# A change to a kernel

A Trainium2 kernel in raw Bass. Each change is traced through the code before it is run; then its result is given, and at the end why.

## The kernel

This version passes the check below. Parts that the changes do not touch are left out, as marked.

~~~python
from contextlib import ExitStack
from dataclasses import dataclass
from typing import Callable
import numpy as np
import concourse.bass as bass
from concourse import mybir
ALU = mybir.AluOpType
ACT = mybir.ActivationFunctionType
AX = mybir.AxisListType
F32 = mybir.dt.float32
F32R = mybir.dt.float32r
BF16 = mybir.dt.bfloat16
I32 = mybir.dt.int32
B, S, D = 32, 128, 128
H, HD = 16, 8
# ... lines 16 to 35 left out
    def batch(self, mul, add=0):
# ... lines 37 to 39 left out
    def group(self, mul, add=0):
# ... lines 41 to 43 left out
    def turn(self, mul, add=0, ahead=0):
# ... lines 45 to 51 left out
def need(engine, semaphore, value):
    if isinstance(value, int) and value <= 0:
        return
    engine.wait_ge(semaphore, value)
# ... lines 56 to 82 left out
class Stage:
# ... lines 84 to 88 left out
    def keep(self, label):
        self.semaphores.kept.append(self.semaphores.nc.alloc_semaphore(f"{self.name}_{label}"))
        return self.semaphores.kept[-1]
# ... lines 92 to 128 left out
class Prepare:
# ... lines 130 to 146 left out
    def load(self, engine, step, of_steps, pieces, loaded):
        each = -(-len(pieces) // of_steps)
        for staging, source in pieces[step * each:(step + 1) * each]:
            engine.dma_start(staging, source).then_inc(loaded, 16)
    def spread_bias(self, engine, by_rel_stored):
        source, by_rel_dram, _ = self.by_rel
        copies = KVH * S // D
        engine.dma_start(by_rel_dram.ap().rearrange("h (p i) r -> (h p) i r", i=copies), source[:].unsqueeze(1).to_broadcast([D, copies, RELS])).then_inc(by_rel_stored, 16)
    def load_bias(self, sp, by_rel_stored, bias_loaded):
        _, by_rel_dram, bias = self.by_rel
        sp.wait_ge(by_rel_stored, 16)
        for h in range(KVH):
            sp.dma_start(bias[:, h % 2, h // 2, :], bass.AP(by_rel_dram, h * S * RELS + S - 1, [[RELS - 1, S], [1, S]])).then_inc(bias_loaded, 16)
# ... lines 160 to 171 left out
    def fold(self, nc, pool, i, folds_loaded, fold_step):
        staging, _, halves, total, factor = self.folds[i]
# ... lines 174 to 181 left out
        nc.gpsimd.tensor_scalar(total[:], halves[:, 0, :], factor, 0.0, ALU.mult, ALU.add).then_inc(fold_step, 1)
class Norm:
    SLOTS = 8
    def __init__(self, nc, ctx):
        def sb(label, shape):
            return ctx.enter_context(nc.sbuf_tensor(label, shape, F32))
# ... lines 188 to 202 left out
        ring, these, plain = slice(slot, slot + n), bass.ds(batch, n), slice(0, n)
# ... lines 204 to 216 left out
def row(x_sb, batch):
    return x_sb[:, bass.ds(batch, 1), :].rearrange("s a d -> s (a d)")
class Opening:
    PIECES = (0, 4, 8, 16, 24, 32)
    def __init__(self, nc, sem, ctx, a, x_sb, norm, ident, identb, by_rel):
        def sb(label, shape, dt=F32):
            return ctx.enter_context(nc.sbuf_tensor(f"load_{label}", shape, dt))
        self.a, self.x_sb, self.norm, self.ident, self.identb, self.by_rel = a, x_sb, norm, ident, identb, by_rel
# ... lines 225 to 239 left out
    def load_x(self, sp, i):
        these = self.batches(i)
        part = slice(these.start, these.stop)
        sp.dma_start(self.x_sb[:, part, :], self.a["x"][part].rearrange("b s d -> s b d")).then_inc(self.x_loaded[i], 16)
# ... lines 244 to 262 left out
        these = self.batches(i)
# ... lines 264 to 274 left out
    def fold_table(self, nc, dve):
# ... lines 276 to 280 left out
        nc.vector.tensor_scalar(self.table_mean[:], self.table_mean[:], 1.0 / REP, None, ALU.mult).then_inc(self.fold_step, 1)
# ... lines 282 to 287 left out
def head_attention(nc, sem, name, x_sb, norm, ident, identb, QK, layers, mask, scale, prepare, opening, make_lead, staging, make_follow, handed):
    with ExitStack() as ctx:
# ... lines 290 to 301 left out
        NL = len(layers)
# ... lines 303 to 326 left out
        if masked:
            mask_in = sb("mask_in", [S, 2, S], I32)
            keep = sb("keep", [S, 2, S])
# ... lines 330 to 336 left out
        loaded, qk_loaded = [sem(f"loaded{i}") for i in range(NL)], [sem(f"qk_loaded{i}") for i in range(NL)]
# ... lines 338 to 352 left out
        qk_stored = [sem.keep(f"qk_stored{p}") for p in range(2)]
# ... lines 354 to 413 left out
        def load_vo_weights(engine, i):
            w = layers[i][0]
            for dst, src in ((wv, w["v"]), (wo, w["o"]), (bv, w["bv"]), (bo, w["bo"])):
                engine.dma_start(dst[i][:], src).then_inc(loaded[i], 16)
        def sp_program(sp):
# ... lines 419 to 429 left out
            if masked:
                sp.dma_start(mask_in[:, 0, :], mask[0]).then_inc(loaded[0], 16)
                sp.dma_start(mask_in[:, 1, :], mask[1]).then_inc(loaded[0], 16)
# ... lines 433 to 435 left out
            def emit(t):
# ... lines 437 to 444 left out
                if t.has(-2 * LA, 2 * NG_ALL - 1 - 2 * LA):
# ... lines 446 to 453 left out
                    row = 0
                    for lo, hi in WINDOWS:
                        n = (hi - lo) * HD
                        source = bass.AP(qk_dram[p], half * HH * GT, [[H * GT, n], [(PARTS + lo) * D * GT, 2], [1, HH * GT]])
                        sp.dma_start(QK[p][half * BASE + row:half * BASE + row + n].rearrange("r c h t -> r c (h t)"), source).then_inc(qk_placed[p], 16)
                        row += n
                to = layer_of(t, FA + 1)
                if kv_src[to] is not None and t.k % 2 == 0 and t.has(-2 * FA, 2 * NG_ALL - 4 - 2 * FA):
# ... lines 462 to 466 left out
                    sp.dma_start(kvT[p][:], kv_src[to][:, bass.ds(t.group(GT, (FA + 1 - to * NG) * GT), GT)]).then_inc(kv_loaded[p], 16)
# ... lines 468 to 479 left out
        def pool_program(pool):
# ... lines 481 to 503 left out
                    def did(ins):
                        nonlocal a
                        a += 1
                        ins.then_inc(split_step, 1)
                        pool.wait_ge(split_step, t.group(SPLITS, FA * SPLITS + a))
                        apart(pool, t, turns_pool)
# ... lines 510 to 521 left out
            def emit(t):
# ... lines 523 to 525 left out
                if not even and t.has(1 - 2 * FA, 2 * NG_ALL - 1 - 2 * FA):
                    split(t)
                    of = layer_of(t, FA)
                    if t.k == 2 * (of * NG - FA) + 1:
                        pool.wait_ge(loaded[of], 16 * LOADS)
                    pool.wait_ge(xn_ready, t.group(1, FA + 1))
                    xg = x_sb[:, bass.ds(t.group(G, (FA - of * NG) * G), G), :]
                    nc.gpsimd.tensor_tensor(xg, xg, bo[of][:].unsqueeze(1).to_broadcast([S, G, D]), ALU.add).then_inc(x_biased, 1)
# ... lines 534 to 553 left out
        def dve_program(dve):
# ... lines 555 to 559 left out
            def read_masks():
                nc.vector.memset(ones[:], 1.0).then_inc(mask_step, 1)
                dve.wait_ge(loaded[0], 16 * LOADS)
                nc.vector.tensor_scalar(keep[:], mask_in[:], 0.0, None, ALU.not_equal).then_inc(mask_step, 1)
                dve.wait_ge(mask_step, 2)
                nc.vector.tensor_reduce(row_any[:], keep[:, 0, :], AX.X, ALU.max).then_inc(mask_step, 1)
            def make_drops():
# ... lines 567 to 569 left out
                nc.vector.tensor_scalar(keep[:], keep[:], -1.0, 1e30, ALU.add, ALU.mult).then_inc(mask_step, 1)
                dve.wait_ge(mask_step, 6)
                nc.vector.tensor_scalar(drop_q[:], keep[:, 0, :], row_any[:, 0:1], None, ALU.mult).then_inc(mask_step, 1)
                nc.vector.tensor_tensor(drop_k[:], keep[:, 1, :], any_all[:], ALU.mult).then_inc(mask_step, 1)
                dve.wait_ge(mask_step, 8)
            def normalise(t):
# ... lines 576 to 583 left out
                for j in range(G):
                    last = norm.normalise(nc, xn[:, j, :], x_sb, t.group(G, (FA + 1 - layer_of(t, FA + 1) * NG) * G + j))
# ... lines 586 to 594 left out
            def emit(t):
# ... lines 596 to 600 left out
                if t.has(2, NB_ALL + 1):
                    dve.wait_ge(y_made, t.batch(1, -1))
                    dve.wait_ge(x_biased, t.group(1, 0))
                    xb = row(x_sb, t.batch(1, -2 - layer_at(t, -2) * B))
                    nc.vector.tensor_tensor(xb, ps_out[:, 1, :], xb, ALU.add).then_inc(x_done, 1)
                maxima(t, 2)
                if t.has(1, NB_ALL):
# ... lines 608 to 611 left out
                    nc.vector.tensor_tensor(o_tok[:], o_spread[:, :, 0:HD], recip[:].unsqueeze(2).to_broadcast([S, H, HD]), ALU.mult).then_inc(o_ready, 1)
# ... lines 613 to 619 left out
                if t.has(2, NB_ALL + 1):
                    dve.wait_ge(x_done, t.batch(1, -1))
                    apart(dve, t, turns_dve)
                    norm.take_stats(nc, x_sb, (t.k - 2) % norm.SLOTS, t.batch(1, -2 - layer_at(t, -2) * B)).then_inc(stats_taken, 1)
# ... lines 624 to 652 left out
        def act_program(act):
# ... lines 654 to 656 left out
            def exp_unit(t, u):
# ... lines 658 to 660 left out
                nc.scalar.activation(E[:, half, heads.start:heads.stop, :], ps_exp[:, u % 2, :].rearrange("k (h q) -> k h q", h=HU), ACT.Exp,
                                     scale=scale).then_inc(exp_done, 1)
            def emit(t):
# ... lines 664 to 687 left out
                if t.k % 2 == 1 and t.has(1 - 2 * FA, 2 * NG_ALL - 1 - 2 * FA):
# ... lines 689 to 692 left out
                    nc.scalar.activation(qk_full[:, 0, :], ps_qk[:, 0, :], ACT.Identity, bias=bq[layer_of(t, FA)][:, 0:1]).then_inc(qk_ready, 1)
                    nc.scalar.activation(qk_full[:, 1, :], ps_qk[:, 1, :], ACT.Identity, bias=bk[layer_of(t, FA)][:, 0:1]).then_inc(qk_ready, 1)
# ... lines 695 to 702 left out
                if prev:
                    of = layer_at(t, -1)
                    if t.k == of * B + 1:
                        act.wait_ge(loaded[of], 16 * LOADS)
                    act.wait_ge(oT_made, t.batch(1, 0))
                    need(act, y_made, t.batch(1, -1))
                    nc.scalar.activation(oT[:], ps_out[:, 0, :], ACT.Identity, bias=bv[of][:, 0:1]).then_inc(oT_ready, 1)
# ... lines 710 to 733 left out
        def pe_program(pe):
            if opening is not None:
                pe.wait_ge(opening.ident_step, 3)
            def count_masks():
                pe.wait_ge(mask_step, 3)
                nc.tensor.matmul(ps_xv[:, 0, 0:S], ones[:], keep[:, 1, :], start=True, stop=True).then_inc(mask_step, 1)
# ... lines 740 to 750 left out
            def scores(t, u):
# ... lines 752 to 762 left out
                if masked and with_max:
                    nc.tensor.matmul(ps_max[:, u % 2, :].rearrange("q (h k) -> q h k", h=HU), identb[:],
                                     drop_q[:].unsqueeze(1).to_broadcast([S, HU, S]), start=True, stop=False, skip_group_check=True)
                if masked and with_exp:
                    nc.tensor.matmul(ps_exp[:, u % 2, :].rearrange("k (h q) -> k h q", h=HU), identb[:],
                                     drop_k[:].unsqueeze(1).to_broadcast([S, HU, S]), start=True, stop=False, skip_group_check=True)
# ... lines 769 to 814 left out
            def project_v(t):
                p, of = slot(t, VA), layer_of(t, VA)
                if t.k == 2 * (of * NG - VA):
                    pe.wait_ge(loaded[of], 16 * LOADS)
# ... lines 819 to 907 left out
def shared_heads(nc, sem, name, x_sb, norm, ident, folded, bias, ctx, bank_scores, bank_pT_v, bank_o, bank_xy, bank_k, bank_q):
    def sb(label, shape, dt=F32, side="left"):
        return ctx.enter_context(nc.sbuf_tensor(f"{name}_{label}", shape, dt, side=side))
# ... lines 911 to 951 left out
    def normalise(t):
        need(dve, xT_made, t.group(1, FG + 1))
        for j in range(G):
            last = norm.normalise(nc, xn[:, j, :], x_sb, t.group(G, (FG + 1) * G + j))
        last.then_inc(xn_ready, 1)
    def dve_step(t):
        even = t.k % 2 == 0
        if t.has(-1, B - 2):
# ... lines 960 to 963 left out
            nc.vector.tensor_tensor(probs[:], E[:], recip[:].unsqueeze(2).to_broadcast([S, KVH, S]), ALU.mult).then_inc(probs_ready, 1)
# ... lines 965 to 977 left out
        if t.has(0, B - 1):
            dve.wait_ge(y_made, t.batch(1, 1))
            xb = row(x_sb, t.batch(1, 0))
            nc.vector.tensor_tensor(xb, ps_xy[:, GT:GT + D], xb, ALU.add).then_inc(x_done, 1)
        if t.has(1, B):
            dve.wait_ge(x_done, t.batch(1, 0))
            apart(dve, t, turns_dve)
            norm.take_stats(nc, x_sb, (t.k - 1) % norm.SLOTS, t.batch(1, -1)).then_inc(stats_taken, 1)
# ... lines 986 to 1023 left out
    def pe_step(t):
# ... lines 1025 to 1059 left out
        if front:
            pe.wait_ge(xT_ready, t.group(1, FG + 1))
            need(pe, qk_ready, t.group(2, 2 * FG))
            for weight, dst in ((wq, ps_q), (wk, ps_k)):
                for j in range(2):
                    last = nc.tensor.matmul(dst[:, j, :], weight[:, j * 128:(j + 1) * 128], xnT[par(t, 2 * FG)][:], start=True, stop=True)
# ... lines 1066 to 1101 left out
MG = 4
# ... lines 1103 to 1112 left out
    def uses(self, mul, add=0):
# ... lines 1114 to 1142 left out
def experts(nc, sem, name, x_sb, norm, ident, QK, w, small, matrices, layer, out, ctx, normed, over):
# ... lines 1144 to 1156 left out
    total = sb("total", [S, B])
    best = sb("best", [S, 2, B])
# ... lines 1159 to 1165 left out
    def load_share(sp, p, group):
        sp.dma_start(share[p][:].rearrange("f e b t -> f (e b t)").unsqueeze(1),
                     cT_dram[bass.ds(group, 1), 0:rows, :, :].rearrange("g e b t -> g (e b t)").partition_broadcast(128)
# ... lines 1169 to 1182 left out
    def psum(label, shape):
        return ctx.enter_context(nc.psum_tensor(f"{name}_{label}", shape, F32))
# ... lines 1185 to 1217 left out
    SECOND = {"logits": (0, 2), "squash": (0, 4), "find0": (0, 6), "mark0": (0, 8), "find1": (0, 9), "mark1": (0, 11), "write": (0, 12),
              "turn": (0, 14), "keep": (0, 15)} if sigmoid_top2 else {
              "logits": (0, 2), "squash": (0, 4), "find0": (0, 7), "mark0": (1, 0), "find1": (1, 2), "mark1": (1, 4), "write": (1, 5),
              "turn": (1, 7), "keep": (1, 8)}
# ... lines 1222 to 1238 left out
    def sp_rest(sp):
# ... lines 1240 to 1244 left out
        for these, semaphore in ((slice(0, HEAD_ROWS), share_head), (slice(HEAD_ROWS, rows), share_loaded[0])):
            sp.dma_start(share[0][:, these].rearrange("f e b t -> f (e b t)").unsqueeze(1),
                         cT_dram[0:1, these, :, :].rearrange("g e b t -> g (e b t)").partition_broadcast(128)).then_inc(semaphore, 16)
        def emit(t):
# ... lines 1249 to 1258 left out
            if is_last and t.has(1, NMG):
                sp.wait_ge(x_added, t.batch(1, 1))
                apart(sp, t, turns_sp)
                these = bass.ds(t.batch(MG, -MG), MG)
                sp.dma_start(out[these].rearrange("b s d -> s b d"), x_sb[:, these, :]).then_inc(x_stored, 16)
# ... lines 1264 to 1266 left out
    def pool_front(pool, t):
        if t.k == -1:
            pool.sem_inc(xl_ready, 1)
        if t.has(0, NMG - 1):
            pool.wait_ge(xh_ready, t.batch(1, 2))
            tokens = bass.ds(t.batch(MT), MT)
            nc.gpsimd.tensor_tensor(xl[:, tokens], xnT[t.k % 2], xh[:, tokens].bitcast(F32), ALU.subtract).then_inc(xl_ready, 1)
    def pool_rest(pool):
        pool_front(pool, Turn(None, NMG - 1))
        over(pool)
        def emit(t):
            for c, (row, up) in enumerate(chunks):
                if not is_last and c in NORM_C and t.has(2, NMG + 1):
                    step = NORM_C.index(c)
# ... lines 1281 to 1287 left out
                if c in both:
                    if c == both[0]:
                        if t.k == 0 and t.reg is None and row < HEAD_ROWS:
# ... lines 1291 to 1293 left out
                    if t.k == 0 and t.reg is None and row == HEAD_ROWS:
# ... lines 1295 to 1297 left out
                    nc.gpsimd.tensor_tensor(as_group(shared_out[c % 2][:]), as_group(act_out[b][:]), share[t.k % 2][:, row, :, :],
                                            ALU.mult).then_inc(weighted, 1)
# ... lines 1300 to 1304 left out
    def dve_front(dve, t):
        if t.has(-1, NMG - 2):
            normed(dve, t.k + 1)
            need(dve, xT_made, t.batch(1, 0))
            for j in range(MG):
                last = norm.normalise(nc, xn[(t.k + 1) % 2][:, j, :], x_sb, t.batch(MG, MG + j))
            last.then_inc(xn_ready, 1)
    step = 0
    def did(ins):
        nonlocal step
        step += 1
        ins.then_inc(route_step, 1)
        nc.vector.wait_ge(route_step, step)
    def per_token(v):
        return v.unsqueeze(2).to_broadcast([S, B // 2, EXP])
    def route_logits(dve, h):
        these = half_of(h, B)
        dve.wait_ge(logits_made, 1 + (h + 1) * NMG // 2)
        did(nc.vector.tensor_tensor(logits[:, these], ps_logits[:, these], router_bias[:].unsqueeze(1).to_broadcast([S, B // 2, SLOTS]), ALU.add))
        if sigmoid_top2:
            dve.sem_inc(squashed, 1)
        else:
            did(nc.vector.tensor_reduce(total[:, these], logits[:, these, 0:EXP], AX.X, ALU.max))
            nc.vector.tensor_tensor(others[:, these], logits[:, these, 0:EXP], per_token(total[:, these]), ALU.subtract).then_inc(squashed, 1)
    def route_weigh(dve, h):
        these, gate = half_of(h, B), combine[:, half_of(h, NMG), EXP, :]
        dve.wait_ge(squashed, 2 * h + 2)
        if not sigmoid_top2:
            did(nc.vector.tensor_scalar(gate, gate, 1.0, None, ALU.add))
            did(nc.vector.reciprocal(gate, gate))
            did(nc.vector.tensor_reduce(total[:, these], probs[:, these], AX.X, ALU.add))
            did(nc.vector.reciprocal(total[:, these], total[:, these]))
            did(nc.vector.tensor_tensor(probs[:, these], probs[:, these], per_token(total[:, these]), ALU.mult))
    def route_find(dve, h, choice):
        these = half_of(h, B)
        source, top = (probs, others)[choice][:, these], best[:, choice, these]
        did(nc.vector.tensor_reduce(top, source, AX.X, ALU.max))
        did(nc.vector.tensor_tensor(hit[:, these], source, per_token(top), ALU.is_equal))
        did(nc.vector.tensor_tensor(hit[:, these], hit[:, these], rank[:].unsqueeze(1).to_broadcast([S, B // 2, EXP]), ALU.mult))
    def route_mark(dve, h, choice):
        these = half_of(h, B)
        mark = chosen[:, choice, these]
        did(nc.vector.tensor_reduce(place[:, these], hit[:, these], AX.X, ALU.max))
        did(nc.vector.tensor_tensor(mark, hit[:, these], per_token(place[:, these]), ALU.is_equal))
        if choice == 0:
            did(nc.vector.tensor_tensor(others[:, these], probs[:, these], mark, ALU.subtract))
            did(nc.vector.tensor_tensor(others[:, these], others[:, these], mark, ALU.subtract))
    def route_write(dve, h):
        these, groups = half_of(h, B), half_of(h, NMG)
        by_expert = combine[:, groups, 0:EXP, :].rearrange("s g e b -> s g b e")
        weight = probs[:, these].rearrange("s (g b) e -> s g b e", b=MG)
        did(nc.vector.tensor_tensor(hit[:, these], chosen[:, 0, these], chosen[:, 1, these], ALU.add))
        if sigmoid_top2:
            did(nc.vector.tensor_tensor(probs[:, these], probs[:, these], hit[:, these], ALU.mult))
            did(nc.vector.tensor_tensor(total[:, these], best[:, 0, these], best[:, 1, these], ALU.add))
            did(nc.vector.reciprocal(total[:, these], total[:, these]))
            factor = total[:, these].rearrange("s (g b) -> s g b", b=MG).unsqueeze(3).to_broadcast([S, NMG // 2, MG, EXP])
        else:
            factor = hit[:, these].rearrange("s (g b) e -> s g b e", b=MG)
        nc.vector.tensor_tensor(by_expert, weight, factor, ALU.mult).then_inc(combined, 1)
# ... lines 1365 to 1377 left out
    def dve_rest(dve):
# ... lines 1379 to 1394 left out
        def make_hidden(t, c):
            row, up = chunks[c]
# ... lines 1397 to 1402 left out
            if row is None or c in both:
# ... lines 1404 to 1408 left out
                nc.vector.tensor_tensor(hidden[b][:], (shared_out[c % 2] if c in both else act_out[b])[:],
                                        ps_up[:, (t.k * n_up + up_at[c]) % UPS, :], ALU.mult).then_inc(hidden_ready, 1)
            else:
# ... lines 1412 to 1416 left out
                if t.k == 0 and t.reg is None and row == HEAD_ROWS:
                    dve.wait_ge(share_loaded[0], 16)
                dve.wait_ge(act_ready, t.batch(C, c + 1))
                nc.vector.tensor_tensor(as_group(hidden[b][:]), as_group(act_out[b][:]), share[t.k % 2][:, row, :, :],
                                        ALU.mult).then_inc(hidden_ready, 1)
# ... lines 1422 to 1427 left out
        def emit(t):
            now, prev = t.has(0, NMG - 1), t.has(1, NMG)
            for c in range(C):
# ... lines 1431 to 1436 left out
                if prev and c == ADD_C:
                    dve.wait_ge(y_turned, t.batch(1, 1))
                    nc.vector.tensor_tensor(x_sb[:, bass.ds(t.batch(MG, -MG), MG), :], ps_tok[:], x_sb[:, bass.ds(t.batch(MG, -MG), MG), :],
                                            ALU.add).then_inc(x_added, 1)
                if not is_last and prev and c == ADD_C + 1:
                    dve.wait_ge(x_added, t.batch(1, 1))
                    apart(dve, t, turns_dve)
                    for j in range(MG):
                        last = norm.take_stats(nc, x_sb, (t.k - 1) % 2 * MG + j, t.batch(MG, j - MG))
# ... lines 1446 to 1456 left out
    def act_front(act, t):
# ... lines 1458 to 1460 left out
        if t.has(0, NMG - 1):
# ... lines 1462 to 1465 left out
            nc.scalar.copy(xh[:, bass.ds(t.batch(MT), MT)], ps_xT[:, t.k % 2, :]).then_inc(xh_ready, 1)
    def route_squash(act, h):
        these = half_of(h, B)
# ... lines 1469 to 1472 left out
        else:
            nc.scalar.activation(probs[:, these], others[:, these], ACT.Exp)
            nc.scalar.activation(combine[:, half_of(h, NMG), EXP, :], logits[:, these, EXP].rearrange("s (g b) -> s g b", b=MG), ACT.Exp,
                                 scale=-1.0).then_inc(squashed, 1)
# ... lines 1477 to 1481 left out
    def act_rest(act):
# ... lines 1483 to 1500 left out
        def emit(t):
            now, prev = t.has(0, NMG - 1), t.has(1, NMG)
            for c in range(C):
# ... lines 1504 to 1515 left out
                if second(t, c, "keep"):
                    keep_combine(act, 1)
        pair_steps(act, emit, FIRST, LOOP_FROM, LOOP_TO, LAST)
    def pe_front(pe, t):
# ... lines 1520 to 1530 left out
        if t.has(1, NMG):
# ... lines 1532 to 1534 left out
            for j in range(MG):
                last = nc.tensor.matmul(ps_logits[:, bass.ds(t.batch(MG, j - MG), 1), :].rearrange("s a e -> s (a e)"),
                                        xnT[(t.k - 1) % 2][:, j * S:(j + 1) * S], router[:], start=True, stop=True)
            last.then_inc(logits_made, 1)
    def pe_rest(pe):
# ... lines 1540 to 1545 left out
        def first_products(t, c, group):
            k = (t.k + group) * C + c
            tokens_hi, tokens_lo = (v[:, bass.ds(t.batch(MT, group * MT), MT)] for v in (xh, xl))
# ... lines 1549 to 1604 left out
W = S
HALF_B = B // 2
CLEARS = 13
PER_HALF = (HALF_B * S * 2 + EXP * (W - 1)) // W
COUNTS = 16
F = 256
def sparse_experts(nc, sem, name, x_sb, norm, ident, QK, w, small, matrices, ctx, normed, over, blank, ahead):
    def sb(label, shape, dt=F32, stack=ctx):
        return stack.enter_context(nc.sbuf_tensor(f"{name}_{label}", shape, dt))
    def psum(label, shape):
        return ctx.enter_context(nc.psum_tensor(f"{name}_{label}", shape, F32))
# ... lines 1616 to 1624 left out
    total, place, best = sb("total", [S, B]), sb("place", [S, B]), sb("best", [S, 2, B])
    many = sb("many", [S, 2, HALF_B + 1, EXP], BF16)
    tables = sb("tables", [S, COUNTS + EXP * EXP + PER_HALF + S])
    before, ones = sb("before", [S, S], BF16), sb("ones", [S, S], BF16)
# ... lines 1629 to 1637 left out
    where = sb("where", [S, HALF_B, EXP])
    slot = sb("slot", [S, 2, HALF_B])
    index = sb("index", [S, 2, B], I32)
    weight = sb("weight", [S, 2, B])
# ... lines 1642 to 1652 left out
    GATHERS = 8
    gathered = [sb(f"gathered{p}", [S, D]) for p in range(GATHERS)]
    stats, moments, var_eps = sb("stats", [S, B, 6]), sb("moments", [S, B, 2]), sb("var_eps", [S, B])
    xs_dram = [nc.dram_tensor(f"{name}_xs_dram{h}", (PER_HALF * W, D), F32).ap() for h in range(2)]
    y_dram = [nc.dram_tensor(f"{name}_y_dram{h}", (PER_HALF * W, D), F32).ap() for h in range(2)]
# ... lines 1658 to 1664 left out
    ps_where = [ps_xT[:, h, 0:(HALF_B + 1) * EXP].rearrange("s (b e) -> s b e", e=EXP) for h in range(2)]
    small_loaded, preset, blanked, cleared = sem("small_loaded"), sem("preset"), sem("blanked"), sem("cleared")
    xn_ready, xT_made, xnT_ready, xh_ready, xl_ready = sem("xn_ready"), sem("xT_made"), sem("xnT_ready"), sem("xh_ready"), sem("xl_ready")
    logits_made, route_step, squashed, marked = sem("logits_made"), sem("route_step"), sem("squashed"), sem("marked")
    counted, placed, mapped = sem("counted"), sem("placed"), sem("mapped")
    scattered = [[sem.keep(f"scattered{h}_{choice}") for choice in range(2)] for h in range(2)]
    xs_loaded = [sem(f"xs_loaded{p}") for p in range(RING)]
    rT_made, rh_ready, rl_ready = sem("rT_made"), sem("rh_ready"), sem("rl_ready")
# ... lines 1673 to 1679 stand in the diff
    UNITS_ALL = B + ROUTED
    TURN_IN, LAG, TURN_H = 5, 3, 1
    FIRST, LAST = -LAG, UNITS_ALL
    SECOND = {"logits": 0, "squash": 1, "find0": 3, "mark0": 4, "find1": 5, "mark1": 6, "count": 7, "place": 8, "map": 10}
    MIX_FROM, MIX_EACH = SHARED + PER_HALF + 6, 2
    LEAD_UNIT, LEAD_ALONE, LEAD_MIX = UNITS_ALL - 13, -3, -2
# ... lines 1686 to 1691 left out
    def unit_of(b):
        return b if b < SHARED else b + ROUTED
# ... lines 1694 to 1715 left out
    def sp_clear(sp, i):
# ... lines 1717 to 1719 left out
        for dram in xs_dram:
            to = dram.rearrange("(p r) d -> p (r d)", p=S).rearrange("p (k n) -> p k n", n=n)
            sp.dma_start(to[:, 2 * i:2 * i + 2, :], blank.unsqueeze(1).to_broadcast([S, 2, n])).then_inc(cleared, 16)
    def sp_rest(sp):
        over(sp)
        for u in range(SHARED - 8, UNITS_ALL + 1):
            n = u + 8
            if exists(n) and routed(n):
                for choice in range(2):
                    sp.wait_ge(scattered[half_of(n)][choice], 16 * HALF_B)
# ... lines 1730 to 1732 left out
            if exists(n) and routed(n):
                sp.wait_ge(y_out, n + 1)
                sp.dma_start(rows_of(y_dram, n), y_sb[n % RING][:]).then_inc(y_stored[n % RING], 16)
    def pool_front(pool, t):
        if t.k == -1:
            pool.sem_inc(xl_ready, 1)
        if t.has(0, NMG - 1):
            pool.wait_ge(xh_ready, t.batch(1, 2))
            tokens = bass.ds(t.batch(MT), MT)
            nc.gpsimd.tensor_tensor(xl[:, tokens], xnT[t.k % 2][:], xh[:, tokens].bitcast(F32), ALU.subtract).then_inc(xl_ready, 1)
    def pool_rest(pool):
# ... lines 1744 to 1749 left out
        for h in range(2):
            pool.wait_ge(placed, h + 1)
            pool.wait_ge(xn_ready, NMG // 2 * (h + 1))
            for b in range(h * HALF_B, (h + 1) * HALF_B):
                if b == 2:
                    pool_front(pool, Turn(None, NMG - 1))
# ... lines 1756 to 1776 stand in the diff
            ahead.lead.pool(At(None, k))
        finish(3)
        pool.wait_ge(rstd_ready, 4)
    def dve_front(dve, t):
        if t.has(-1, NMG - 2):
            normed(dve, t.k + 1)
            for j in range(MG):
                last = norm.normalise(nc, xn[t.k + 1][:, j, :], x_sb, t.batch(MG, MG + j))
            last.then_inc(xn_ready, 1)
    step = 0
    def did(ins):
        nonlocal step
        step += 1
        ins.then_inc(route_step, 1)
        nc.vector.wait_ge(route_step, step)
    def per_token(v):
        return v.unsqueeze(2).to_broadcast([S, HALF_B, EXP])
    def route_logits(dve, h):
        these = half(h, B)
        dve.wait_ge(logits_made, 1 + (h + 1) * NMG // 2)
        nc.vector.tensor_tensor(logits[:, these], ps_logits[:, these, 0:EXP], router_bias[:, 0:EXP].unsqueeze(1).to_broadcast([S, HALF_B, EXP]),
                                ALU.add).then_inc(squashed, 1)
    def route_find(dve, h, choice):
        these = half(h, B)
        source, top = (probs, others)[choice][:, these], best[:, choice, these]
        if choice == 0:
# ... lines 1803 to 1805 left out
        did(nc.vector.tensor_tensor(hit[:, these], hit[:, these], rank[:].unsqueeze(1).to_broadcast([S, HALF_B, EXP]), ALU.mult))
    def route_mark(dve, h, choice):
        these = half(h, B)
        mark = chosen[:, choice, these]
        did(nc.vector.tensor_reduce(place[:, these], hit[:, these], AX.X, ALU.max))
        did(nc.vector.tensor_tensor(mark, hit[:, these], per_token(place[:, these]), ALU.is_equal))
        if choice == 0:
            did(nc.vector.tensor_tensor(others[:, these], probs[:, these], mark, ALU.subtract))
            did(nc.vector.tensor_tensor(others[:, these], others[:, these], mark, ALU.subtract))
    def route_count(dve, h):
        these = half(h, B)
        nc.vector.tensor_tensor(many[:, h, 0:HALF_B, :], chosen[:, 0, these], chosen[:, 1, these], ALU.add).then_inc(marked, 1)
    def route_place(dve, h):
        these = half(h, B)
# ... lines 1820 to 1822 left out
        did(nc.vector.tensor_tensor(more[:], ps_where[h][:, HALF_B, :].unsqueeze(2).to_broadcast([S, EXP, COUNTS]),
                                    above.unsqueeze(1).to_broadcast([S, EXP, COUNTS]), ALU.is_gt))
        did(nc.vector.tensor_reduce(tiles[:], more[:], AX.X, ALU.add))
        did(nc.vector.tensor_tensor(base_of[:], tiles[:].unsqueeze(1).to_broadcast([S, EXP, EXP]), earlier, ALU.mult))
        did(nc.vector.tensor_reduce(base[:], base_of[:], AX.X, ALU.add))
        did(nc.vector.tensor_tensor(where[:], ps_where[h][:, 0:HALF_B, :], base[:].unsqueeze(1).to_broadcast([S, HALF_B, EXP]), ALU.add))
        for choice in range(2):
            did(nc.vector.tensor_tensor(hit[:, these], where[:], chosen[:, choice, these], ALU.mult))
            did(nc.vector.tensor_reduce(slot[:, choice], hit[:, these], AX.X, ALU.add))
        nc.vector.tensor_copy(index[:, :, these], slot[:]).then_inc(placed, 1)
    def route_map(dve, h):
        these = half(h, B)
        did(nc.vector.tensor_scalar(tiles[:], tiles[:], float(W), None, ALU.mult))
        did(nc.vector.tensor_tensor(base[:], base[:], tiles[:], ALU.add))
        did(nc.vector.tensor_tensor(ended[:], base[:].unsqueeze(1).to_broadcast([S, PER_HALF, EXP]),
                                    starts.unsqueeze(2).to_broadcast([S, PER_HALF, EXP]), ALU.is_le))
        did(nc.vector.tensor_reduce(tile_of[:], ended[:], AX.X, ALU.add))
        did(nc.vector.tensor_scalar(tile_of[:], tile_of[:], float(EXP - 1), None, ALU.min))
# ... lines 1841 to 1847 stand in the diff
        dve.wait_ge(small_loaded, 64)
        nc.vector.tensor_copy(before[:], tables[:, COUNTS + EXP * EXP + PER_HALF:]).then_inc(preset, 1)
        dve.wait_ge(preset, 3)
        route_logits(dve, 0)
    def dve_choose(dve):
        route_find(dve, 0, 0)
# ... lines 1854 to 1858 left out
    def dve_rest(dve):
        over(dve)
        route_place(dve, 0)
        def make_hidden(u):
            dve.wait_ge(act_ready, u + 1)
            need(dve, hT_made, u - 2)
            nc.vector.tensor_tensor(hidden[u % 3][:], act_out[u % 3][:], ps_gu[:, u % 2, F:], ALU.mult).then_inc(hidden_ready, 1)
# ... lines 1866 to 1874 left out
        def take_out(u):
            dve.wait_ge(last_done, u + 1)
            high, low = ps_y[u % 2][:, 0:D], ps_y[u % 2][:, D:2 * D]
            to = y_sb[u % RING][:] if routed(u) else row(x_sb, batch_of(u))
            if routed(u):
                need(dve, y_stored[u % RING], 16 * (stored_of(u) - 1))
                nc.vector.tensor_copy(to, high).then_inc(half_added, 1)
            else:
# ... lines 1883 to 1896 stand in the diff
            nc.vector.bn_aggr(moments[:, b, :], stats[:, b, :]).then_inc(moments_ready, 1)
        for u in range(FIRST, LAST + 1):
            if exists(u - 1):
                take_out(u - 1)
            if exists(u + LAG):
# ... lines 1902 to 1915 left out
                route_find(dve, 1, 1)
            if u == SECOND["mark1"]:
                route_mark(dve, 1, 1)
                route_count(dve, 1)
            if u == SECOND["place"]:
# ... lines 1921 to 1928 stand in the diff
            if u == LEAD_FRONT[1]:
                ahead.lead.dve(At(None, -5))
        dve.wait_ge(rstd_ready, 2)
        for k in range(LEAD_ALONE, ahead.steps().stop):
# ... lines 1933 to 1940 stand in the diff
        if t.k == -1:
            act.sem_inc(xnT_ready, 1)
            act.sem_inc(xh_ready, 1)
        if t.has(0, NMG - 1):
            act.wait_ge(xT_made, t.batch(1, 1))
# ... lines 1946 to 1948 left out
            nc.scalar.copy(xh[:, bass.ds(t.batch(MT), MT)], ps_xT[:, t.k % 2, :]).then_inc(xh_ready, 1)
    def route_squash(act, h):
        these = half(h, B)
# ... lines 1952 to 1955 left out
    def act_rest(act):
# ... lines 1957 to 1962 left out
            act.wait_ge(hT_made, u + 1)
            need(act, last_done, u - 2)
            nc.scalar.copy(hT_hi[u % 3][:], ps_hT[:, u % 2, 0:F]).then_inc(hi_ready, 1)
        def take_x_hi(u):
            n = u - SHARED
# ... lines 1968 to 1973 stand in the diff
            if exists(u + TURN_H):
                take_hi(u + TURN_H)
            if exists(u + TURN_IN) and routed(u + TURN_IN):
                take_x_hi(u + TURN_IN)
            if u == FIRST:
# ... lines 1979 to 1990 stand in the diff
            pe.sem_inc(logits_made, 1)
        if t.has(0, NMG - 1):
            pe.wait_ge(xn_ready, t.batch(1, 1))
            need(pe, xh_ready, t.batch(1, 0))
            for j in range(MG):
                last = nc.tensor.transpose(ps_xT[:, t.k % 2, j * S:(j + 1) * S], xn[t.k][:, j, :], ident[:])
            last.then_inc(xT_made, 1)
        if t.has(1, NMG):
# ... lines 1999 to 2001 left out
            for j in range(MG):
                last = nc.tensor.matmul(ps_logits[:, bass.ds(t.batch(MG, j - MG), 1), :].rearrange("s a e -> s (a e)"),
                                        xnT[(t.k - 1) % 2][:, j * S:(j + 1) * S], router[:], start=True, stop=True)
            last.then_inc(logits_made, 1)
    def pe_rest(pe):
        over(pe)
        expert = {}
        def first_products(u):
            if routed(u):
# ... lines 2011 to 2014 left out
                high, low = (m[:, bass.ds(expert[u] * 4, 4), :].rearrange("d a f -> d (a f)") for m in (gate_up_hi, gate_up_lo))
# ... lines 2016 to 2033 left out
        def last_products(u):
            pe.wait_ge(lo_ready, u + 1)
            need(pe, y_out, u - 1)
# ... lines 2037 to 2039 left out
            for c in range(2):
                at = bass.ds(expert[u] * 2 + c, 1) if routed(u) else slice(c, c + 1)
# ... lines 2042 to 2054 left out
        def count(h):
# ... lines 2056 to 2059 left out
            for b in range(HALF_B):
                last = nc.tensor.matmul(ps_where[h][:, b + 1:, :], ones[:], many[:, h, b, :].unsqueeze(1).to_broadcast([S, HALF_B - b, EXP]),
                                        start=False, stop=b == HALF_B - 1, skip_group_check=True)
# ... lines 2063 to 2083 left out
        pe.wait_ge(y_out, UNITS_ALL)
# ... lines 2085 to 2088 left out
def decoder(nc, a, out):
    scale = HD ** -0.5
    with ExitStack() as ctx:
        def sb(stack, label, shape, dt=F32):
            return stack.enter_context(nc.sbuf_tensor(label, shape, dt))
        x_sb = sb(ctx, "x_sb", [S, B, D])
# ... lines 2095 to 2100 left out
        def heads(sem, name, layers, mask, prepare, opening, make_lead, staging, make_follow):
            names = ("q", "k", "v", "o", "bq", "bk", "bv", "bo")
            return head_attention(nc, sem, name, x_sb, norm, ident, identb, QK, [({c: a[f"{layer}_{c}"] for c in names}, kv) for layer, kv in layers],
                           mask, scale, prepare, opening, make_lead, staging, make_follow, None if make_lead is None else handed)
# ... lines 2105 to 2126 left out
        def mixture(sem, layer, small, made):
            name = f"experts{layer}"
            def follow(stack, normed, over, blank):
                w = {c: a[f"{name}_{c}"] for c in ("router", "router_bias", "rank")}
                if layer == 0:
                    w["tables"] = a[f"{name}_tables"]
                    return sparse_experts(nc, sem, name, x_sb, norm, ident, QK, w, small, made, stack, normed, over, blank, ahead)
                return experts(nc, sem, name, x_sb, norm, ident, QK, w, small, made, layer, out, stack, normed, over)
            return follow
        with ExitStack() as shared:
            folded = [sb(shared, f"shared1_{c}", [D, FEAT]) for c in "qkvo"]
            with ExitStack() as first:
                made = matrices(first, 0)
                small = router_tiles(first, 0)
                with ExitStack() as staging:
# ... lines 2142 to 2145 left out
                    folds = [(sb(staging, f"shared1_{c}_whole", [D, REP, FEAT]), a[f"shared1_{c}"], halves, total, factor)
                             for c, total, factor in zip("qkvo", folded, (1.0, 1.0 / REP, 1.0 / REP, 1.0))]
                    opening = Opening(nc, first_sems.stage("load"), staging, a, x_sb, norm, ident, identb, by_rel)
# ... lines 2149 to 2152 left out
            with ExitStack() as second:
                made = matrices(second, 1)
                small = router_tiles(second, 1)
                with ExitStack() as staging:
                    shared_sem = sems.stage("shared1")
                    def lead(stack, *banks):
                        ahead.lead = shared_heads(nc, shared_sem, "shared1", x_sb, norm, ident, folded, bias, stack, *banks)
# ... lines 2160 to 2269 left out
~~~

## The check

Each version is built for the chip and then run in the instruction-level simulator with its race detector on. The run must end, and the outputs must be finite and agree with the reference within bounds. A version can fail by a data race, a semaphore race, a deadlock, NaN or inf, wrong values, a read of memory that it has not written, or a refusal by the build. The simulator fills memory that was never written with NaN and refuses most reads of bytes that still belong to an earlier tile.

## Change 1, to the kernel above

~~~diff
--- before.py
+++ after.py
@@ -1673,7 +1673,8 @@
     first_done, act_ready, hidden_ready, hT_made = sem("first_done"), sem("act_ready"), sem("hidden_ready"), sem("hT_made")
     hi_ready, lo_ready, last_done, half_added, y_out = sem("hi_ready"), sem("lo_ready"), sem("last_done"), sem("half_added"), sem("y_out")
     y_stored = [sem(f"y_stored{p}") for p in range(RING)]
-    loaded = [sem.keep(f"gathered{p}") for p in range(GATHERS)]
+    loaded = [sem.keep(f"gathered{choice}") for choice in range(2)]
+    weights_ready, weighed = sem("weights_ready"), sem("weighed")
     mixed, stats_taken, moments_ready, var_ready, rstd_ready = sem("mixed"), sem("stats_taken"), sem("moments_ready"), sem("var_ready"), sem("rstd_ready")
     SHARED = 32
     ROUTED = 2 * PER_HALF
@@ -1756,21 +1757,32 @@
                 for choice in range(2):
                     need(pool, scattered[h][choice], 16 * (b - h * HALF_B))
                     pool.indirect_dma_start(xs_dram[h], bass.IndirectOffsetOnAxis(index[:, choice, b:b + 1], 0), xn[b // MG][:, b % MG, :], None).then_inc(scattered[h][choice], 16)
+        def add_mixed(b):
+            pool.wait_ge(y_out, unit_of(b) + 1)
+            for choice in range(2):
+                n = 2 * b + choice
+                pool.wait_ge(weighed, n + 1)
+                need(pool, mixed, n)
+                nc.gpsimd.tensor_tensor(row(x_sb, b), row(x_sb, b), gathered[n % GATHERS][:], ALU.add).then_inc(mixed, 1)
         for h in range(2):
             for p in range(RING):
                 last = max(u for u in range(SHARED, SHARED + (h + 1) * PER_HALF) if u % RING == p)
                 pool.wait_ge(y_stored[p], 16 * stored_of(last))
             for b in range(h * HALF_B, (h + 1) * HALF_B):
-                if b == h * HALF_B + 9:
+                if b == h * HALF_B + 10:
                     finish(2 * h)
                 if b in LEAD_TURNS:
                     ahead.lead.pool(At(None, LEAD_TURNS[b]))
                 for choice in range(2):
                     n = 2 * b + choice
                     if n >= 2:
-                        pool.wait_ge(loaded[(n - 2) % GATHERS], 16 * ((n - 2) // GATHERS + 1))
+                        pool.wait_ge(loaded[choice], 16 * b)
                     need(pool, mixed, n - GATHERS + 1)
-                    pool.indirect_dma_start(gathered[n % GATHERS][:], None, y_dram[h], bass.IndirectOffsetOnAxis(index[:, choice, b:b + 1], 0)).then_inc(loaded[n % GATHERS], 16)
+                    pool.indirect_dma_start(gathered[n % GATHERS][:], None, y_dram[h], bass.IndirectOffsetOnAxis(index[:, choice, b:b + 1], 0)).then_inc(loaded[choice], 16)
+                if b >= h * HALF_B + 2:
+                    add_mixed(b - 2)
+            for b in range((h + 1) * HALF_B - 2, (h + 1) * HALF_B):
+                add_mixed(b)
             if h == 0:
                 finish(1)
         for k in range(max(LEAD_TURNS.values()) + 1, ahead.steps().stop):
@@ -1841,7 +1853,7 @@
         nc.vector.tensor_scalar(expert_of[:, h, :], tile_of[:], 1.0, None, ALU.add).then_inc(mapped, 1)
         did(nc.vector.tensor_tensor(total[:, these], best[:, 0, these], best[:, 1, these], ALU.add))
         did(nc.vector.reciprocal(total[:, these], total[:, these]))
-        did(nc.vector.tensor_tensor(weight[:, :, these], best[:, :, these], total[:, these].unsqueeze(1).to_broadcast([S, 2, HALF_B]), ALU.mult))
+        nc.vector.tensor_tensor(weight[:, :, these], best[:, :, these], total[:, these].unsqueeze(1).to_broadcast([S, 2, HALF_B]), ALU.mult).then_inc(weights_ready, 1)
     def dve_logits(dve):
         nc.vector.memset(many[:], 0.0).then_inc(preset, 1)
         nc.vector.memset(ones[:], 1.0).then_inc(preset, 1)
@@ -1883,14 +1895,7 @@
                 nc.vector.tensor_tensor(to, high, to, ALU.add).then_inc(half_added, 1)
             dve.wait_ge(half_added, u + 1)
             nc.vector.tensor_tensor(to, low, to, ALU.add).then_inc(y_out, 1)
-        def mix(b):
-            dve.wait_ge(y_out, unit_of(b) + 1)
-            for choice in range(2):
-                n = 2 * b + choice
-                dve.wait_ge(loaded[n % GATHERS], 16 * (n // GATHERS + 1))
-                if choice == 1:
-                    dve.wait_ge(mixed, n)
-                nc.vector.scalar_tensor_tensor(row(x_sb, b), gathered[n % GATHERS][:], weight[:, choice, b:b + 1], row(x_sb, b), ALU.mult, ALU.add).then_inc(mixed, 1)
+        def take_mixed(b):
             dve.wait_ge(mixed, 2 * b + 2)
             nc.vector.bn_stats(stats[:, b, :], row(x_sb, b)).then_inc(stats_taken, 1)
             dve.wait_ge(stats_taken, b + 1)
@@ -1921,8 +1926,8 @@
                 route_place(dve, 1)
             if u == SECOND["map"]:
                 route_map(dve, 1)
-            if (u - MIX_FROM) % MIX_EACH == 0 and 0 <= u - MIX_FROM < MIX_EACH * HALF_B:
-                mix((u - MIX_FROM) // MIX_EACH)
+            if (u - MIX_FROM) % MIX_EACH == 0 and 0 < u - MIX_FROM <= MIX_EACH * HALF_B:
+                take_mixed((u - MIX_FROM) // MIX_EACH - 1)
             if u == LEAD_FRONT[0]:
                 dve.wait_ge(rstd_ready, 1)
                 ahead.lead.dve(At(None, -7))
@@ -1933,8 +1938,9 @@
             if k == 9:
                 dve.wait_ge(rstd_ready, 3)
             ahead.lead.dve(At(None, k))
-            if 0 <= k - LEAD_MIX < HALF_B:
-                mix(HALF_B + k - LEAD_MIX)
+            if 0 < k - LEAD_MIX <= HALF_B:
+                take_mixed(HALF_B + k - LEAD_MIX - 1)
+        take_mixed(B - 1)
         dve.wait_ge(moments_ready, B)
         dve.wait_ge(rstd_ready, 4)
     def act_front(act, t):
@@ -1968,6 +1974,12 @@
             act.wait_ge(rT_made, n + 1)
             need(act, first_done, u - 2)
             nc.scalar.copy(rh[n % 3][:], xT_of(u)).then_inc(rh_ready, 1)
+        def weigh(b):
+            act.wait_ge(weights_ready, b // HALF_B + 1)
+            for choice in range(2):
+                n = 2 * b + choice
+                act.wait_ge(loaded[choice], 16 * (b + 1))
+                nc.scalar.activation(gathered[n % GATHERS][:], gathered[n % GATHERS][:], ACT.Identity, scale=weight[:, choice, b:b + 1]).then_inc(weighed, 1)
         for u in range(FIRST, LAST + 1):
             if exists(u + LAG):
                 squash(u + LAG)
@@ -1979,12 +1991,16 @@
                 act_front(act, Turn(None, NMG - 1))
             if u == SECOND["squash"]:
                 route_squash(act, 1)
+            if (u - MIX_FROM) % MIX_EACH == 0 and 0 <= u - MIX_FROM < MIX_EACH * HALF_B:
+                weigh((u - MIX_FROM) // MIX_EACH)
             for front, at in enumerate(LEAD_FRONT):
                 if u - at in (2, 4, 6):
                     ahead.lead.act_early(front, (u - at) // 2 - 1)
         act.wait_ge(hi_ready, UNITS_ALL)
         for k in range(LEAD_ALONE, ahead.steps().stop):
             ahead.lead.act(At(None, k))
+            if 0 <= k - LEAD_MIX < HALF_B:
+                weigh(HALF_B + k - LEAD_MIX)
     def pe_front(pe, t):
         if t.k == -1:
             pe.wait_ge(small_loaded, 48)
~~~

### Trace

1. The hunks in order.
   - Semaphores: the eight `gathered{p}` become two, indexed by choice. `weights_ready` and `weighed` are new.
   - Pool: `add_mixed(b)` adds `gathered` into `x_sb`. `finish(2 * h)` moves from offset 9 to offset 10. Gathers wait on and increment `loaded[choice]`. `add_mixed(b - 2)` trails each pair of gathers, and two more adds follow each half.
   - `route_map`: the last product increments `weights_ready` instead of going through `did`.
   - DVE: `mix` becomes `take_mixed`, which keeps only the statistics. It is called one slot later, with an extra `take_mixed(B - 1)` at the tail.
   - ACT: `weigh(b)` scales `gathered` in place. It is called at the old `mix` slots.

2. Can `loaded[choice]` be met by mixed increments? The gather of batch b is preceded by `pool.wait_ge(loaded[choice], 16 * b)` when `n >= 2`.
   - At b=0 there is no wait. At b=1 the wait is 16, at b=17 it is 272, and at b=31 it is 496.
   - Each choice therefore has one gather in flight, and the b earlier ones on that semaphore have landed in full.
   - ACT's `act.wait_ge(loaded[choice], 16 * (b + 1))` then needs exactly gathers 0..b. It cannot be filled by gather b+1, which is issued only after that same value.
   - The Trainium skill's DMA page warns of two DMAs in flight sharing a semaphore; here there is never a second one. The last value, 512, is waited on by `weigh(31)`.

3. Are the eight gather buffers reused too early? Gather n keeps `need(pool, mixed, n - GATHERS + 1)`.
   - n=8 needs 1, n=9 needs 2, n=63 needs 56.
   - `mixed` is now incremented by Pool's add, which first waits `weighed >= n + 1`. So `mixed >= n - 7` covers both ACT's rewrite and Pool's read of n-8.
   - Program order on Pool: on entry to batch b the adds emitted run through b-3, giving 2(b-2) = 2b-4 increments. Gather 2b+1 needs 2b-6. At b=4 four increments have been emitted against a need of 2.
   - Pool does not wait here for an instruction it has yet to emit.

4. Is `weigh` ordered and legal? It reads and writes `gathered[n % GATHERS]` in SBUF with fp32 `scale=weight[:, choice, b:b + 1]`, a [128, 1] operand, which the ScalarE page allows.
   - `weight` is written by the product that increments `weights_ready`: once per half, at `route_map(dve, 0)` and at u=10. ACT waits `b // HALF_B + 1`, so 1 for b=0..15 and 2 for b=16..31.
   - The two halves write disjoint columns, so reading the first half does not meet the second write.
   - `weighed` is incremented only by ACT, in n order, so n+1 names the nth scaling.

5. Does removing `did` leave the next route step unguarded? The removed increment takes its Python `step` and its wait with it, so later `route_step` counts stay consistent.
   - The unwaited product reads `best[:, :, these]` and `total[:, these]`. The second half uses other columns of both.
   - `base` and `tiles`, reused by `route_place(dve, 1)`, were last read by steps still under `did`, or by the `mapped` product, which reads only `tile_of`. The `did` steps after that product stay as they were.

6. Is `x_sb` ordered between DVE and Pool? DVE's `take_out(b)` ends with `then_inc(y_out, 1)`, and Pool waits `unit_of(b) + 1`. With SHARED=32 and b<32 that is b+1, the shared unit's result.
   - Choice 1 has `need(pool, mixed, n)` with n=2b+1, so it waits for the first add. Choice 0 waits 2b.
   - `bn_stats` waits `mixed >= 2 * b + 2`.
   - Operands are fp32 in SBUF, legal for a GpSimd `tensor_tensor`.

7. Are the call ranges complete? `HALF_B` is 16.
   - DVE first loop: `u - MIX_FROM` = 2, 4, .. 32 gives b=0, 1, .. 15. The last slot is `MIX_FROM + 32` = `PER_HALF + 70`, and LAST = `32 + 2 * PER_HALF`, so it fits when PER_HALF is at least 38. EXP is not printed; EXP=8 would give PER_HALF = (4096+1016)//128 = 39, MIX_FROM = 77, last slot 109 and LAST 110.
   - DVE second loop: k=-1 gives b=16, k=13 gives b=30, k=14 gives b=31.
   - ACT: k=-2 gives 16 and k=13 gives 31, as `mix` ran in the working kernel.
   - The old code needed k=13, so `ahead.steps().stop` is at least 14. At exactly 14 the tail call supplies b=31 once. Were it larger, b=31 would run twice: at 15 the second `bn_stats` would follow the first `bn_aggr` with no wait between them that covers it, a race. The value is left out; the tail call fits 14 exactly.

8. Can `finish` wait for an add that follows it? `dve_rest` waits for `rstd_ready` 1 to 4, four quarters of eight batches.
   - At b=10, before that batch's add, Pool has emitted adds through 7, so batches 0..7 are available. Offset 9 would have had only 0..6, which explains the move.
   - At b=26 adds run through 23, enough for three quarters. Before `finish(1)` the two extra adds supply 14 and 15.
   - DVE's `take_mixed(7)` falls at u=93 and LEAD_UNIT is 97 under EXP=8. That would put it before the wait on `rstd_ready` 1 if `LEAD_FRONT[0]` is LEAD_UNIT; its definition is left out.

9. Is there a cycle through ACT? At u=77 `weigh(0)` waits for gather 0, which needs first-half outputs stored, through unit 70. DVE takes unit 70 out at u=71, and ACT has already issued its work for units past 77. Pool's add of batch 0 needs only `weigh(0)`, and gather 2 is emitted before it.
   - Middle: Pool in batch 10 waits for `weigh(7)` before `finish(0)`. That is ACT's u=91, needing products only a few units ahead; DVE held at 97 has already taken out 96.
   - Second half: `weigh(26)` stands after `lead.act(8)`, and gather 26 after `finish(2)`. That finish needs `take_mixed(23)`, after `lead.dve(6)`, and ACT can run through step 7 before it blocks. DVE's wait for `rstd_ready` 3 comes at k=9, later than 6.

10. Do lead turns on Pool close a cycle? `ahead.lead.pool(At(None, LEAD_TURNS[b]))` runs on entry to b, with adds emitted through b-3. If that turn needed `lead.dve(b - 18)`, it would need `take_mixed(b - 2)` first, not yet emitted. A need for `lead.dve(b - 19)` is safe. `LEAD_TURNS` and the lead's Pool body are left out, so this is a residual risk and not a finding.

11. Weighing: no printed line gives a fault. The riskiest access is the gather overwriting a slot that ACT rewrites and Pool reads. It is closed by `need(pool, mixed, n - GATHERS + 1)`, since `mixed` follows `weighed`. The remaining risk is a deadlock through unseen lead turns; a duplicated last statistic ranks below it. The forecast is a pass.

Verdict before the run: it passes the check (chance of passing: 76 in 100).

### Result

The version passed the check. It also gave the right result on a Trainium2 chip.

## Why change 1 passed

A near version read memory that it had not written, or went out of bounds:

~~~text
RuntimeError: Attempt to read data for sbuf tensor experts0_gathered0 (id: 143) accessed memory that's potentially conflicting with
  - heads0_parts1 (line 292, 
~~~

From that version to this one (the hunks that bear on the fault; 10 others are left out):

~~~diff
--- before.py
+++ after.py
@@ -1769,7 +1777,11 @@
                     n = 2 * b + choice
                     if n >= 2:
-                        pool.wait_ge(loaded[(n - 2) % GATHERS], 16 * ((n - 2) // GATHERS + 1))
+                        pool.wait_ge(loaded[choice], 16 * b)
                     need(pool, mixed, n - GATHERS + 1)
-                    pool.indirect_dma_start(gathered[n % GATHERS][:], None, y_dram[h], bass.IndirectOffsetOnAxis(index[:, choice, b:b + 1], 0), compute_op=ALU.add).then_inc(loaded[n % GATHERS], 16)
+                    pool.indirect_dma_start(gathered[n % GATHERS][:], None, y_dram[h], bass.IndirectOffsetOnAxis(index[:, choice, b:b + 1], 0)).then_inc(loaded[choice], 16)
+                if b >= h * HALF_B + 2:
+                    add_mixed(b - 2)
+            for b in range((h + 1) * HALF_B - 2, (h + 1) * HALF_B):
+                add_mixed(b)
             if h == 0:
                 finish(1)
~~~

The weak place is the first touch of each `gathered` slot. `gathered` holds eight [S, D] fp32 tiles in SBUF, and no printed line clears them before the first gather.

In this version the gather into `gathered[n % GATHERS][:]` has no `compute_op`, so it only writes its destination. The first reader is ACT's `weigh`, which scales the tile in place after `act.wait_ge(loaded[choice], 16 * (b + 1))`. By then gather b of that choice has landed. Pool's add waits on `weighed`, and reuse of a slot is held by `need(pool, mixed, n - GATHERS + 1)`.

The near version's gather carried `compute_op=ALU.add`. The Trainium skill's DMA page states the deciding rule: an accumulating DMA reads its destination and writes it later. That gather therefore read `gathered0` before anything had written it there. The message names `experts0_gathered0` and, as the other owner of the bytes, `heads0_parts1`. The first gather, n=0, is the likely access, since the message does not print the instruction. Dropping `compute_op=ALU.add` removes that read. The new adds go into `x_sb`, which already holds live data.

The trace in hindsight. Step 2 decided it: the `loaded` count admits ACT's first read only after that gather has landed. Steps 3 and 6 close slot reuse and the order on `x_sb`. Recounted, two details are off and neither changes the verdict. In step 9, Pool waits for `weigh(7)` at the end of batch 9, in `add_mixed(b - 2)`, and not in batch 10; the wait still precedes `finish(0)`. In step 3, adds through b-3 is only a lower bound at b=16 and b=17, where the two extra adds have already run through 15.

No step asked whether a gather reads its own destination, which is where the near version broke; the plain gather closes it. Steps 7 to 10 rest partly on left-out lines: EXP, `ahead.steps().stop`, `finish`, `LEAD_FRONT`, `LEAD_TURNS` and the lead's Pool body. The pass settles step 10's deadlock doubt for this build. On step 7's doubled `take_mixed(B - 1)` it shows that no race was reported; the stop value is still not printed.

To carry over. When a gather into SBUF changes between accumulating and plain copy, check whether it reads its destination and what wrote those bytes before the first one; then check that the first engine to read them waits for that gather's full count.
